# A change to a kernel

A Trainium2 kernel in raw Bass for eight cores. Each change is traced through the code before it is run; then its result is given, and at the end why.

## The inputs

From the reference program:

~~~python
kernel_name = 'mk_seq_postln_d1_jaxref_1024_8173a2'
def setup_inputs(seed: int = 0):
    np.random.seed(seed)
    _w = jnp.asarray
    def _L0_attn_setup():
        import jax, jax.numpy as jnp
        import numpy as np
        B, S, D_IN = (2, 2048, 1024)
        H, D_HEAD = (16, 64)
        key = jax.random.key(seed)
        k1, k2, k3 = jax.random.split(key, 3)
        x = jax.random.normal(k1, (B, S, D_IN), dtype=jnp.float32)
        kernel = jax.random.normal(k2, (3, H, D_IN, D_HEAD), dtype=jnp.float32) * np.float32(np.sqrt(2.0 / D_IN))
        WO = jax.random.normal(k3, (1, H * D_HEAD, D_IN), dtype=jnp.float32) * np.float32(np.sqrt(2.0 / (H * D_HEAD)))
        return {'x': x, 'kernel': kernel, 'WO': WO}
    _L0_attn_in = _L0_attn_setup()
    def _L0_ffn_setup():
        import jax, jax.numpy as jnp
        import numpy as np
        DIM = 1024
        def _reference_tuple_inner(x, W_r, W_k, W_v, mu_r, mu_k):
            B, T, C = x.shape
            x_prev = jnp.concatenate([jnp.zeros((B, 1, C), x.dtype), x[:, :-1, :]], axis=1)
            xr = mu_r * x + (1.0 - mu_r) * x_prev
            xk = mu_k * x + (1.0 - mu_k) * x_prev
            r = jax.nn.sigmoid(jnp.einsum('btc,dc->btd', xr, W_r))
            k = jnp.einsum('btc,dc->btd', xk, W_k)
            k_act = jnp.square(jax.nn.relu(k))
            out = r * jnp.einsum('btc,dc->btd', k_act, W_v)
            new_state = x[:, -1, :]
            return (out, new_state)
        key = jax.random.key(seed)
        ks = jax.random.split(key, 6)
        B, T, C = (8, 2048, DIM)
        x = jax.random.normal(ks[0], (B, T, C), dtype=jnp.float32)
        s = 1.0 / np.sqrt(C)
        W_r = jax.random.uniform(ks[1], (C, C), jnp.float32, -s, s)
        W_k = jax.random.uniform(ks[2], (C, C), jnp.float32, -s, s)
        W_v = jax.random.uniform(ks[3], (C, C), jnp.float32, -s, s)
        mu_r = jax.random.uniform(ks[4], (C,), jnp.float32)
        mu_k = jax.random.uniform(ks[5], (C,), jnp.float32)
        return {'x': x, 'W_r': W_r, 'W_k': W_k, 'W_v': W_v, 'mu_r': mu_r, 'mu_k': mu_k}
    _L0_ffn_in = _L0_ffn_setup()
    _d = {
        "L0_attn_x": _L0_attn_in["x"],
        "L0_attn_kernel": _L0_attn_in["kernel"],
        "L0_attn_WO": _L0_attn_in["WO"],
        "L0_ffn_W_r": _L0_ffn_in["W_r"],
        "L0_ffn_W_k": _L0_ffn_in["W_k"],
        "L0_ffn_W_v": _L0_ffn_in["W_v"],
        "L0_ffn_mu_r": _L0_ffn_in["mu_r"],
        "L0_ffn_mu_k": _L0_ffn_in["mu_k"],
    }
    _x0 = _d["L0_attn_x"]
    _d["L0_attn_x"] = jax.random.normal(jax.random.fold_in(jax.random.key(seed), 1), (16, 2048, 1024), dtype=_x0.dtype)
    del _x0
    return _d
~~~

## The kernel

This version passes the check below. Parts that the changes do not touch are left out, as marked.

~~~python
import contextlib
import numpy as np
import ml_dtypes
import concourse.bass as bass
import concourse.mybir as mybir
from concourse.bass_utils import run_bass_kernel_spmd
F32 = mybir.dt.float32
BF16 = mybir.dt.bfloat16
AF = mybir.ActivationFunctionType
ALU = mybir.AluOpType
D = 1024
S = 2048
NSEQ = 2
NCH = 8
QT = 512
NT = S // QT
NU = NSEQ * NT
NHP = 8
NKT = S // 128
NB = 64
JB = 8
NR = 6
VW = 192
YW = QT + 4
SCALE = 1.0 / 65536.0
EPS = 1e-5
WK, WV, WQ, WO, FR, FK, FV = range(7)
WEIGHT = {"K": WK, "V": WV, "Q": WQ, "WO": WO, "R": FR, "FK": FK, "FV": FV}
GROUPS = ("K", "V", "Q", "WO", "R", "FK", "FV", "ST")
SPLIT = (0, 1, 4, 5, 6, 7)
FULL = 2
def span(h):
    return (0, QT) if h == FULL else (h * 256, h * 256 + 256)
def parts_of(grp):
    kind = grp[0]
    if kind == "K":
        return [(kind, 2 * grp[2] + grp[4], grp[1])]
    if kind == "V":
        return [(kind, 2 * grp[2], grp[1]), (kind, 2 * grp[2] + 1, grp[1])]
    if kind == "ST":
        return []
    return [(kind, grp[2], grp[1], grp[3] if len(grp) > 3 else FULL)]
# ... lines 43 to 67 left out
def halves_of(grp):
    _, u, oc, h = grp
    return (FULL,) if u not in SPLIT else (0, 1) if h == FULL else (h,)
def pieces(h):
    return 8 if h == FULL else 4
def plan():
    order = []
    now = {"pe": 0.0, "act": 0.0, "dve": 0.0}
    at = {}
    part, bank_of = {}, {}
    bank, banks_used = [0.0, 0.0], [0]
    later = []
    side, chain = [], []
    def dve(ready, cost):
        now["dve"] = max(now["dve"], ready + 0.1) + cost
        return now["dve"]
    def act(ready, cost):
        now["act"] = max(now["act"], ready + 0.1) + cost
        return now["act"]
    def weight(grp):
        return 0.5 if grp[0] == "V" or len(grp) > 3 and grp[0] != "V" and grp[-1] != FULL and grp[0] != "K" else 1.0
    def quarter(s, q):
        if s == 0 and q == 0:
            out = []
            for tb in range(4):
                out += [("K", s, q, tb, 0), ("K", s, q, tb, 1)]
                if tb == 0:
                    out += [("Q", 0, 0), ("Q", 0, 1)]
                out += [("V", s, q, tb, tt) for tt in range(4)]
            return out
        return [("K", s, q, tb, i) for i in range(2) for tb in range(4)] + [
            ("V", s, q, tb, tt) for tb in range(4) for tt in range(4)]
# ... lines 100 to 117 left out
        elif kind in ("R", "FK"):
# ... lines 119 to 124 left out
        return max(at[x] for x in need)
    def out_of(tok):
        _, u, w, h, i = tok
        if w == 1 and (h != FULL or i % 2):
            p = i // 2 if h == FULL else i
            order.append(("OUT", u, h, p))
            if u < NU - 1:
                order.append(("XF", u + 1, p))
                at["XF", u + 1] = now["dve"] + 9.0
# ... lines 134 to 163 left out
    def piece(queue):
# ... lines 165 to 187 left out
        if kind == "R":
            bank[b] = act(now["pe"], 0.62 if short == 1 else 0.4)
            at[grp] = act(now["act"], 1.4 if short == 1 else 0.85)
        elif kind == "ST":
            at[grp] = bank[b] = now["pe"]
            if grp[3] == 1:
                norm(grp[1], grp[2], grp[4])
        else:
            free = 0.68 if short == 1 else 0.44
            cost = {"K": 0.0, "V": 0.0, "Q": 0.0, "WO": 0.95, "FK": 0.62, "FV": 1.55}[kind]
            if u == NU - 1:
                cost = {"FK": 0.7, "FV": 0.62}.get(kind, 0.0)
            bank[b] = dve(max(now["pe"], at["R", u, grp[2], grp[3]] if kind == "FV" else 0.0), free)
            now["dve"] += cost * (1.0 if short == 1 or kind == "V" else 0.65)
            at[grp] = now["dve"]
            if u == NU - 1 and kind in ("WO", "FV") and grp[2] % 2:
                order.append(("SQ", u, 0 if kind == "WO" else 1, grp[2] - 1, grp[3]))
                at[grp] = act(now["dve"], 1.3)
        if grp == ("Q", NT - 1, 7):
            order.append(("X", 1, NT - 1))
            at["X", 1, NT - 1] = now["pe"] + 13
        flush()
    def begun(queue):
        return bool(queue) and (0 < part.get(queue[0], 0) or queue[0][0] == "ST" and queue[0][3] == 1)
    def there(queue):
        if not queue:
            return False
        r = ready(queue[0])
        return r is not None and r <= now["pe"]
    def until(goal):
        while goal not in at:
            if any(tok == goal and all(x in at for x in need) for tok, need, _ in later):
                flush(goal)
                continue
            for queue in (chain, side):
                if begun(queue):
                    break
            else:
                queue = side if goal in side else chain
                if not queue or ready(queue[0]) is None:
                    flush(next(tok for tok, need, _ in later if all(x in at for x in need)))
                    continue
            piece(queue)
    waiting = []
    def product():
        u, b = waiting.pop(0)
        hp, j = divmod(b, JB)
        if j == 0:
            now["pe"] = max(now["pe"], at.get("pv", 0.0))
        now["pe"] = max(now["pe"], at["exp", u, b]) + 0.98
        order.append(("P", u, b))
        at["P", u, b] = now["pe"]
        if j == JB - 1:
            if hp:
                until(("NM", u, hp - 1))
            elif u:
                until(("NM", u - 1, 7))
            order.append(("N", u, hp))
            at["pv"] = dve(now["pe"], 1.4)
            at["rec", u, hp] = act(at["pv"], 1.85)
            need = [("rec", u, hp)]
            if u:
                need.append(("WO", u - 1, 7, 1 if u - 1 in SPLIT else FULL))
            later.append((("NM", u, hp), need, 1.4))
    order += [("init",)]
    for p in range(4):
        order.append(("XF", 0, p))
    at["XF", 0] = 0.0
    side += quarter(0, 0) + [("Q", 0, oc) for oc in (2, 3)]
    for q in (1, 2, 3):
        side += quarter(0, q)
        if q < 3:
            side += [("Q", 0, oc) for oc in (2 * q + 2, 2 * q + 3)]
    for u in range(NU):
        s, t = divmod(u, NT)
        nq = [("Q", u + 1, oc) for oc in range(8)] if u < NU - 1 else []
        if u == 3:
            for x in range(NT - 1):
                order.append(("X", 1, x))
                at["X", 1, x] = now["pe"] + 12 * (x + 1)
            side += quarter(1, 0) + nq[0:2] + quarter(1, 1) + nq[2:]
        elif u == 4:
# ... lines 270 to 272 left out
        for b in range(NB):
            hp, j = divmod(b, JB)
            if j == 0:
                until(("Q", u, hp))
# ... lines 277 to 282 left out
            done = 0.0
            end = at["exp", waiting[0][0], waiting[0][1]] if waiting else now["pe"]
            while True:
                flush()
# ... lines 287 to 291 left out
                elif there(chain):
                    queue = chain
                elif there(side) and (done < pace or early):
                    queue = side
                else:
                    break
                if not early and (done >= quota or queue is side and done >= max(pace, 1.0)):
                    break
                done += weight(queue[0])
# ... lines 301 to 307 left out
            if waiting:
                product()
            waiting.append((u, b))
            if b == 0 and u:
                chain += chain_of(u - 1)
# ... lines 313 to 321 left out
def ordinals(order):
    seen, n = {}, {}
    for tok in order:
        seen[tok[0]] = seen.get(tok[0], 0) + 1
        n[tok] = seen[tok[0]]
    return n
def banks(order):
    place, before, had = {}, {}, [None, None]
    turn = 0
    for tok in order:
# ... lines 332 to 340 left out
def weight_loads(order):
    first, last, end = {}, {}, {}
    for i, tok in enumerate(order):
# ... lines 344 to 349 left out
    for key, (begin, grp) in first.items():
# ... lines 351 to 355 left out
        for key, slot in zip(keys, slots):
            old = holds[slot]
            assert old is None or end[old] < begin
            holds[slot] = key
            loads[key] = (slot, old, last[old] if old else None, key[:2] not in seen, grp)
            seen.add(key[:2])
    return loads
def build_nc():
    nc = bass.Bass("TRN2", target_bir_lowering=False, dynamic_dma_scratch_size=8192)
    xT = nc.dram_tensor("xT", [NSEQ, D, S], F32, kind="ExternalInput")
    wts = nc.dram_tensor("wts", [7, 8, 128, 1024], F32, kind="ExternalInput")
    mus = nc.dram_tensor("mus", [128, 18], F32, kind="ExternalInput")
    outT = nc.dram_tensor("outT", [NSEQ, D, S], F32, kind="ExternalOutput")
    wsc = nc.dram_tensor("wsc", [7, 8, 128, 1024], BF16, kind="Internal")
    order = plan()
    n = ordinals(order)
    place, before = banks(order)
# ... lines 373 to 375 left out
    for key, (slot, old, after, fresh, grp) in loads.items():
        room.setdefault(after, []).append(key)
        begins.setdefault(grp, []).append(key)
        from_input[key] = (from_input[old] if old else 0) + fresh
        from_copy[key] = (from_copy[old] if old else 0) + (not fresh)
    with contextlib.ExitStack() as ctx:
        sbt = lambda name, shape, dt: ctx.enter_context(nc.sbuf_tensor(name, shape, dt))
        pst = lambda name, shape: ctx.enter_context(nc.psum_tensor(name, shape, F32))
        sem = lambda name: ctx.enter_context(nc.semaphore(name))
        KTB = sbt("ktb", [128, NHP * S], BF16)
        VTB = sbt("vtb", [128, NKT * NHP * VW], BF16)
        XTB = sbt("xtb", [128, NT * NCH * QT], BF16)
        WR = sbt("wr", [128, NR * 1024], BF16)
        QTB = sbt("qtb", [128, NCH * QT], BF16)
        PB = sbt("pb", [128, 2 * 2048], BF16)
        ABA = sbt("aba", [128, NCH * QT], BF16)
        XKA = sbt("xka", [128, NCH * QT], BF16)
        XRA = sbt("xra", [128, NCH * QT], BF16)
        RG = sbt("rg", [128, NCH * QT], BF16)
        Y1 = sbt("y1", [128, NCH * YW], F32)
        SA = [sbt("sa0", [128, QT], F32), sbt("sa1", [128, QT], F32)]
        SB = [sbt("sb0", [128, QT], F32), sbt("sb1", [128, QT], F32)]
        TA = [sbt("ta0", [128, QT], F32), sbt("ta1", [128, QT], F32)]
        TB = [sbt("tb0", [128, QT], F32), sbt("tb1", [128, QT], F32)]
        DN = sbt("dn", [128, QT], F32)
        SF = sbt("sf", [128, QT], F32)
        REST = sbt("rest", [128, 16], F32)
        SG = sbt("sg", [128, QT], F32)
        LNM = sbt("lnm", [128, QT], F32)
        RST = sbt("rst", [128, QT], F32)
        ONES = sbt("ones", [128, 128], BF16)
        MUS = sbt("musb", [128, 18], F32)
        SQ = [pst("psa", [128, 1024]), pst("psb", [128, 1024])]
        PVA = pst("pspva", [128, 512])
        PVB = pst("pspvb", [128, 512])
        BANK = [pst("psg0", [128, 512]), pst("psg1", [128, 512])]
        mus_in = sem("mus_in")
        x_in = [sem(f"x_in{t}") for t in range(NT)]
        xf_in = [sem(f"xf_in{p}") for p in range(4)]
        y_out = [sem(f"y_out{p}") for p in range(4)]
        wts_in = [sem(f"wts_in{i}") for i in range(NR)]
        wsc_in = [sem(f"wsc_in{i}") for i in range(NR)]
        wsc_out = [sem(f"wsc_out{i}") for i in range(NR)]
        mm_done = {kind: sem(f"{kind}_mm") for kind in GROUPS}
        S_mm, P_mm = sem("S_mm"), sem("P_mm")
        exp_done, R_ev, R_done = sem("exp_done"), sem("R_ev"), sem("R_done")
        rec_done, rstd_done, a_step = sem("rec_done"), sem("rstd_done"), sem("a_step")
        sq_done, scaled_done = sem("sq_done"), sem("scaled_done")
        const_set = sem("const_set")
        K_ev, V_ev, Q_ev, WO_ev = sem("K_ev"), sem("V_ev"), sem("Q_ev"), sem("WO_ev")
        FK_ev, kact_done, FV_ev = sem("FK_ev"), sem("kact_done"), sem("FV_ev")
        mean_ev, var_ev = sem("mean_ev"), sem("var_ev")
        pva_ev, pvb_ev, norm_done = sem("pva_ev"), sem("pvb_ev"), sem("norm_done")
        ysq_done, y2sq_done, apply_done = sem("ysq_done"), sem("y2sq_done"), sem("apply_done")
        mix_done, y2_done, v_step = sem("mix_done"), sem("y2_done"), sem("v_step")
        def ch(buf, k, c0=0, c1=QT):
            return buf[:, k * QT + c0:k * QT + c1]
        def y1c(j, c0=0, c1=QT, shift=0):
            return Y1[:, j * YW + 4 + c0 - shift:j * YW + 4 + c1 - shift]
        def ch2(buf, k, c0, c1):
            return bass.AP(buf, k * QT + c0, [[NCH * QT, 128], [QT, 2], [1, c1 - c0]])
        def y1c2(j, c0, c1, shift=0):
            return bass.AP(Y1, j * YW + 4 + c0 - shift, [[NCH * YW, 128], [YW, 2], [1, c1 - c0]])
        def twice(buf, c0, c1):
            return bass.AP(buf, c0, [[QT, 128], [0, 2], [1, c1 - c0]])
        def both(buf, w):
            return bass.AP(buf, 0, [[QT, 128], [w, 2], [1, w]])
        def k_act(u, oc, c0=0, c1=QT):
            return ch(XTB if u in SPLIT else XRA, oc, c0, c1)
        def freed(tok):
            kind = tok[0]
            if kind == "ST":
                return (mean_ev if tok[3] == 0 else var_ev), n["LN", tok[1], tok[2], tok[4]]
            ev = {"K": K_ev, "V": V_ev, "Q": Q_ev, "WO": WO_ev, "R": R_ev, "FK": FK_ev, "FV": FV_ev}
            return ev[kind], n[tok]
        with nc.Block() as block:
            @block.tensor
            def _(pe):
                def mm(out, lhsT, rhs, start, stop, tp=None):
                    return pe.matmul(out, lhsT, rhs, start=start, stop=stop, tile_position=tp,
                                     skip_group_check=True)
                for tok in order:
                    kind = tok[0]
                    if kind == "mm":
                        _, grp, k0, k1 = tok
                        kind = grp[0]
# ... lines 462 to 473 left out
                        wb = [loads[key][0] * 1024 for key in parts_of(grp)]
                        if kind == "K" or kind == "V":
                            _, s, q, tb, i = grp
                            if k0 == 0:
# ... lines 478 to 502 left out
                        else:
# ... lines 504 to 506 left out
                            if k0 == 0:
                                if kind == "Q":
                                    pe.wait_ge(x_in[u % NT], 16 * (u // NT + 1))
                                elif kind == "WO" and oc == 0:
                                    pe.wait_ge(norm_done, n["NM", u, NHP - 1])
                                elif kind in ("R", "FK") and oc == 0:
                                    for x in halves_of(grp):
# ... lines 514 to 516 left out
                            for k in range(k0, k1):
                                if kind == "Q":
                                    src = XTB[:, ((u % NT) * NCH + k) * QT:((u % NT) * NCH + k + 1) * QT]
                                elif kind == "FV":
                                    src = k_act(u, k, c0, c1)
                                else:
                                    src = ch({"WO": ABA, "R": XRA, "FK": XKA}[kind], k, c0, c1)
                                last = mm(out[:, 0:c1 - c0], WR[:, wb[0] + k * 128:wb[0] + (k + 1) * 128], src,
                                          k == 0, k == 7)
                        if k1 == 8:
                            last.then_inc(mm_done[kind], 1)
                    elif kind == "S":
                        _, u, b = tok
                        s, t = divmod(u, NT)
                        hp, j = divmod(b, JB)
                        if j == 0:
                            pe.wait_ge(Q_ev, n["Q", u, hp])
                        if t == 0 and j % 2 == 0:
                            pe.wait_ge(K_ev, n["K", s, hp // 2, j // 2, hp % 2])
                        for e in range(2):
                            if n[tok] > 1:
                                pe.wait_ge(exp_done, 2 * (n[tok] - 2) + e + 1)
                            c = hp * S + (2 * j + e) * 128
                            mm(SQ[e][:, 0:512], KTB[0:64, c:c + 128],
                               QTB[0:64, hp * QT:(hp + 1) * QT], True, True, tp=(0, 0))
                            mm(SQ[e][:, 512:1024], KTB[64:128, c:c + 128],
                               QTB[64:128, hp * QT:(hp + 1) * QT], True, True, tp=(64, 0)).then_inc(S_mm, 1)
                    elif kind == "P":
                        _, u, b = tok
                        s, t = divmod(u, NT)
                        hp, j = divmod(b, JB)
                        g = n["S", u, b]
                        if u == 0 and b == 0:
                            pe.wait_ge(const_set, 1)
                        pe.wait_ge(exp_done, 2 * g)
                        if j % 2 == 0 and t == 0:
                            pe.wait_ge(V_ev, n["V", s, hp // 2, j // 2, 3])
                        pb = ((g - 1) % 2) * 2048
                        heads = n["N", u, hp] - 1
                        for half, pv in ((0, PVA), (1, PVB)):
                            if j == 0 and heads:
                                pe.wait_ge(pvb_ev if half else pva_ev, heads)
                            for e in range(2):
                                kt = 2 * j + e
                                c = (kt * NHP + hp) * VW + 64 * half
                                last = mm(pv[:, :], VTB[:, c:c + 128],
                                          PB[:, pb + 1024 * e + 512 * half:pb + 1024 * e + 512 * half + 512],
                                          kt == 0, kt == NKT - 1)
                        last.then_inc(P_mm, 1)
            @block.scalar
            def _(act):
                step = 0
                act.wait_ge(mus_in, 16)
                for tok in order:
                    kind = tok[0]
                    if kind == "S":
                        g = n[tok]
                        pb = ((g - 1) % 2) * 2048
                        if g > 2:
                            act.wait_ge(P_mm, g - 2)
                        for e in range(2):
                            act.wait_ge(S_mm, 2 * (g - 1) + e + 1)
                            act.activation(PB[:, pb + 1024 * e:pb + 1024 * (e + 1)], SQ[e][:, :], AF.Exp,
                                           scale=SCALE).then_inc(exp_done, 1)
                    elif kind == "N":
                        i = n[tok] % 2
                        if n[tok] > 1:
                            act.wait_ge(norm_done, n[tok] - 1)
                        act.wait_ge(pva_ev, n[tok])
                        act.activation(DN[0:64, :], TA[i][64:128, :], AF.Ln)
                        act.wait_ge(pvb_ev, n[tok])
                        act.activation(DN[64:128, :], TB[i][0:64, :], AF.Ln).then_inc(a_step, 1)
                        step += 1
                        act.wait_ge(a_step, step)
                        act.activation(DN[:, :], DN[:, :], AF.Exp, scale=-1.0).then_inc(rec_done, 1)
                    elif kind == "LN":
                        _, u, w, h = tok
                        c0, c1 = span(h)
                        act.wait_ge(var_ev, n[tok])
                        act.activation(RST[:, c0:c1], RST[:, c0:c1], AF.Ln, bias=MUS[:, 16:17]).then_inc(a_step, 1)
                        step += 1
                        act.wait_ge(a_step, step)
                        act.activation(RST[:, c0:c1], RST[:, c0:c1], AF.Exp, scale=-0.5).then_inc(rstd_done, 1)
                    elif kind == "R":
                        _, u, oc, h = tok
                        act.wait_ge(mm_done["R"], n[tok])
                        if n[tok] > 1:
                            act.wait_ge(R_done, n[tok] - 1)
                        c0, c1 = span(h)
                        w = c1 - c0
                        act.activation(SG[:, 0:w], BANK[place[tok]][:, 0:w], AF.Exp, scale=-1.0).then_inc(R_ev, 1)
                        act.wait_ge(R_ev, n[tok])
                        act.activation(SG[:, 0:w], SG[:, 0:w], AF.Ln, bias=MUS[:, 17:18]).then_inc(a_step, 1)
                        step += 1
                        act.wait_ge(a_step, step)
                        act.activation(ch(RG, oc, c0, c1), SG[:, 0:w], AF.Exp, scale=-1.0).then_inc(R_done, 1)
                    elif kind == "SQ":
                        _, u, w, oc, h = tok
# ... lines 615 to 617 left out
                        else:
                            act.wait_ge(y2_done, n["FV", u, oc + 1, h])
                        act.activation(ch2(RG, oc, c0, c1), y1c2(oc, c0, c1), AF.Copy).then_inc(a_step, 1)
                        step += 1
                        act.wait_ge(a_step, step)
                        act.activation(ch2(XKA, oc, c0, c1), ch2(RG, oc, c0, c1), AF.Square).then_inc(sq_done, 1)
                    elif kind == "MX" and tok[1] == NU - 1:
                        _, u, to, h, i = tok
                        c0, c1 = span(h)
                        act.wait_ge(apply_done, n["AP", u, 0, h, i])
                        act.wait_ge(mix_done, n[tok] - 2)
                        for e in range(2):
                            j = 2 * i + e
                            col = j + (8 if to == "FK" else 0)
                            inst = act.activation(SB[n[tok] % 2][:, e * 256:e * 256 + 256], y1c(j, c0, c1), AF.Copy,
                                                  scale=MUS[:, col:col + 1])
                        inst.then_inc(scaled_done, 1)
            @block.vector
            def _(dve):
                steps = [0]
                def own(inst):
                    steps[0] += 1
                    inst.then_inc(v_step, 1)
                    return steps[0]
                def settle(at=None):
                    dve.wait_ge(v_step, steps[0] if at is None else at)
                last_mix = {tok[1]: tok for tok in order if tok[0] == "MX"}
                own(dve.memset(Y1[:, 0:4], 0.0))
                own(dve.memset(ONES[:, :], 1.0 / 1024.0))
                own(dve.memset(bass.AP(VTB, 64, [[NKT * NHP * VW, 128], [VW, NKT * NHP], [1, 64]]), 1.0))
                settle()
                dve.engine_nop().then_inc(const_set, 1)
                dve.wait_ge(mus_in, 16)
                own(dve.tensor_scalar(REST[:, :], MUS[:, 0:16], -1.0, 1.0, ALU.mult, ALU.add))
                settle()
                def squares(oc, h, done):
                    c0, c1 = span(h)
                    if h == FULL:
                        rg, xka, y = ch(RG, oc), ch(XKA, oc), y1c(oc)
                    else:
                        rg, xka, y = ch2(RG, oc - 1, c0, c1), ch2(XKA, oc - 1, c0, c1), y1c2(oc - 1, c0, c1)
                    own(dve.tensor_copy(rg, y))
                    settle()
                    dve.tensor_tensor(xka, rg, rg, ALU.mult).then_inc(done, 1 if h == FULL else 2)
                for tok in order:
                    kind = tok[0]
                    if kind == "K":
# ... lines 665 to 667 left out
                        if s:
                            dve.wait_ge(S_mm, 2 * n["S", NT - 1, hp * JB + JB - 1])
                        dve.tensor_copy(KTB[:, hp * S + tb * QT: hp * S + (tb + 1) * QT],
                                        BANK[place[tok]][:, :]).then_inc(K_ev, 1)
                    elif kind == "V":
                        _, s, q, tb, tt = tok
                        dve.wait_ge(mm_done["V"], n[tok])
                        if s:
                            dve.wait_ge(P_mm, n["P", NT - 1, (2 * q + 1) * JB + JB - 1])
                        elif tok == ("V", 0, 0, 0, 0):
                            dve.wait_ge(const_set, 1)
                        c = ((tb * 4 + tt) * NHP + 2 * q) * VW
                        src = BANK[place[tok]]
                        dve.tensor_copy(
                            bass.AP(VTB, c, [[NKT * NHP * VW, 128], [VW, 2], [128, 2], [1, 64]]),
                            src[:, 0:256].rearrange("p (a b c) -> p a b c", a=2, b=2)).then_inc(V_ev, 1)
                    elif kind == "Q":
                        _, u, oc = tok
                        dve.wait_ge(mm_done["Q"], n[tok])
                        if u:
                            dve.wait_ge(S_mm, 2 * n["S", u - 1, oc * JB + JB - 1])
                        dve.tensor_copy(ch(QTB, oc), BANK[place[tok]][:, :]).then_inc(Q_ev, 1)
                    elif kind == "N":
                        _, u, hp = tok
                        i = n[tok] % 2
                        dve.wait_ge(P_mm, n["P", u, hp * JB + JB - 1])
                        dve.tensor_copy(TA[i][:, :], PVA[:, :]).then_inc(pva_ev, 1)
                        dve.tensor_copy(TB[i][:, :], PVB[:, :]).then_inc(pvb_ev, 1)
                    elif kind == "NM":
                        _, u, hp = tok
                        i = n["N", u, hp] % 2
                        dve.wait_ge(rec_done, n["N", u, hp])
                        if u:
                            dve.wait_ge(mm_done["WO"], n["WO", u - 1, 7, 1 if u - 1 in SPLIT else FULL])
                        dve.tensor_tensor(ABA[0:64, hp * QT:(hp + 1) * QT], TA[i][0:64, :], DN[0:64, :], ALU.mult)
                        dve.tensor_tensor(ABA[64:128, hp * QT:(hp + 1) * QT], TB[i][64:128, :], DN[64:128, :],
                                          ALU.mult).then_inc(norm_done, 1)
                    elif kind == "WO":
                        _, u, oc, h = tok
                        c0, c1 = span(h)
                        dve.wait_ge(mm_done["WO"], n[tok])
                        if oc % 2 == 0 and h != 1:
                            dve.wait_ge(xf_in[oc // 2], 16 * (u + 1))
                        dve.tensor_tensor(y1c(oc, c0, c1), BANK[place[tok]][:, 0:c1 - c0], y1c(oc, c0, c1),
                                          ALU.add).then_inc(WO_ev, 1)
                        if u < NU - 1 and (oc % 2 or h == FULL):
                            dve.wait_ge(WO_ev, n[tok])
                            squares(oc, h, ysq_done)
                    elif kind == "LN":
# ... lines 717 to 722 left out
                        dve.wait_ge(mean_ev, n[tok])
                        own(dve.tensor_tensor(RST[:, c0:c1], LNM[:, c0:c1], LNM[:, c0:c1], ALU.mult))
                        settle()
                        dve.scalar_tensor_tensor(RST[:, c0:c1], RST[:, c0:c1], -1.0,
                                                 BANK[sq][:, o0:o0 + c1 - c0], ALU.mult, ALU.add).then_inc(var_ev, 1)
                    elif kind == "AP":
                        _, u, w, h, i = tok
                        c0, c1 = span(h)
                        if i == 0:
                            dve.wait_ge(rstd_done, n["LN", u, w, h])
                        if n[tok] > 2:
                            dve.wait_ge(apply_done, n[tok] - 2)
# ... lines 735 to 737 left out
                        else:
                            sa, y = both(sa, 256), y1c2(2 * i, c0, c1)
                            mean, rstd = twice(LNM, c0, c1), twice(RST, c0, c1)
                        own(dve.tensor_tensor(sa, y, mean, ALU.subtract))
                        settle()
                        dve.tensor_tensor(y, sa, rstd, ALU.mult).then_inc(apply_done, 1)
                    elif kind == "MX":
                        _, u, to, h, i = tok
                        c0, c1 = span(h)
                        out, col = (XRA, 0) if to == "R" else (XKA, 8)
                        if i == 0 and h != 1 and u % NT == 0 and to == ("FK" if u in SPLIT else "R"):
                            own(dve.memset(bass.AP(Y1, 3, [[NCH * YW, 128], [YW, 8], [1, 1]]), 0.0))
                            settle()
                        sb = SB[n[tok] % 2]
                        if u < NU - 1:
                            dve.wait_ge(apply_done, n["AP", u, 0, h, i])
                            if n[tok] > 2:
                                dve.wait_ge(mix_done, n[tok] - 2)
# ... lines 756 to 773 left out
                        if tok == last_mix.get(u):
                            own(inst)
                            settle()
                            inst = dve.tensor_copy(
                                bass.AP(Y1, 3, [[NCH * YW, 128], [YW, 8], [1, 1]]),
                                bass.AP(Y1, QT + 3, [[NCH * YW, 128], [YW, 8], [1, 1]]))
                        inst.then_inc(mix_done, 1)
                    elif kind == "FK":
                        _, u, oc, h = tok
                        c0, c1 = span(h)
                        src = BANK[place[tok]][:, 0:c1 - c0]
                        dve.wait_ge(mm_done["FK"], n[tok])
                        tmp = SF[:, 0:c1 - c0]
                        if n[tok] > 1:
                            dve.wait_ge(kact_done, n[tok] - 1)
                        if oc == 0:
                            dve.wait_ge(mix_done, n["MX", u, "FK", h, pieces(h) - 1])
                        dve.tensor_single_scalar(tmp, src, 0.0, ALU.max).then_inc(FK_ev, 1)
                        dve.wait_ge(FK_ev, n[tok])
                        dve.tensor_tensor(k_act(u, oc, c0, c1), tmp, tmp, ALU.mult).then_inc(kact_done, 1)
                    elif kind == "FV":
                        _, u, oc, h = tok
# ... lines 796 to 804 left out
                        dve.tensor_tensor(SF[:, 0:w], ch(RG, oc, c0, c1), BANK[place[tok]][:, 0:w],
                                          ALU.mult).then_inc(FV_ev, 1)
                        dve.wait_ge(FV_ev, n[tok])
                        dve.tensor_tensor(y1c(oc, c0, c1), SF[:, 0:w], y1c(oc, c0, c1), ALU.add).then_inc(y2_done, 1)
                        if u < NU - 1 and (oc % 2 or h == FULL):
                            dve.wait_ge(y2_done, n[tok])
                            squares(oc, h, y2sq_done)
            @block.sync
            def _(sp):
                def load(key):
                    slot, old, after, fresh, _ = loads[key]
                    sp.wait_ge(mm_done[old[0]], n[after])
                    if loads[old][3]:
                        sp.wait_ge(wsc_out[slot], 16 * from_input[old])
                    sp.dma_start(WR[:, slot * 1024:(slot + 1) * 1024],
                                 wsc[WEIGHT[key[0]], key[1], :, :]).then_inc(wsc_in[slot], 16)
                def keep(key):
                    slot = loads[key][0]
                    sp.wait_ge(wts_in[slot], 16 * from_input[key])
                    sp.dma_start(wsc[WEIGHT[key[0]], key[1], :, :],
                                 WR[:, slot * 1024:(slot + 1) * 1024]).then_inc(wsc_out[slot], 16)
                    stored[key[:2]] = (slot, 16 * from_input[key])
                stored = {}
                sp.dma_start(MUS[:, :], mus[:, :]).then_inc(mus_in, 16)
                for tok in order:
                    if tok[0] == "mm" and tok[2] == 0:
                        for key in begins.get(tok[1], []):
                            if loads[key][3]:
                                keep(key)
                    for key in room.get(tok, []):
                        if not loads[key][3]:
                            slot, value = stored[key[:2]]
                            sp.wait_ge(wsc_out[slot], value)
                            load(key)
            @block.gpsimd
            def _(pool):
                def x_tile(s, t):
                    return bass.AP(xT, s * D * S + t * QT, [[S, 128], [128 * S, 8], [1, QT]])
                def load_x(s, t):
                    if s:
                        pool.wait_ge(mm_done["K"], n["K", 0, 3, t, 1])
                        pool.wait_ge(mm_done["V"], n["V", 0, 3, t, 3])
                        pool.wait_ge(mm_done["Q"], n["Q", t, 7])
                        if t == 0:
                            pool.wait_ge(mm_done["FV"], n["FV", 1, 7, FULL])
                    pool.dma_start(bass.AP(XTB, t * NCH * QT, [[NT * NCH * QT, 128], [QT, 8], [1, QT]]),
                                   x_tile(s, t)).then_inc(x_in[t], 16)
                def load_w(key):
                    slot, old, after, fresh, _ = loads[key]
                    if old is not None:
                        pool.wait_ge(mm_done[old[0]], n[after])
                        if loads[old][3]:
                            pool.wait_ge(wsc_out[slot], 16 * from_input[old])
                    pool.dma_start(WR[:, slot * 1024:(slot + 1) * 1024],
                                   wts[WEIGHT[key[0]], key[1], :, :]).then_inc(wts_in[slot], 16)
                first = room[None]
                load_w(first[0])
                load_x(0, 0)
                for key in first[1:]:
                    load_w(key)
                for t in range(1, NT):
                    load_x(0, t)
                for tok in order:
                    kind = tok[0]
                    if kind == "X":
                        load_x(tok[1], tok[2])
                    elif kind == "XF":
                        _, u, p = tok
                        s, t = divmod(u, NT)
                        if u:
                            pool.wait_ge(y_out[p], 16 * u)
                        pool.dma_start(bass.AP(Y1, 2 * p * YW + 4, [[NCH * YW, 128], [YW, 2], [1, QT]]),
                                       bass.AP(xT, s * D * S + 2 * p * 128 * S + t * QT,
                                               [[S, 128], [128 * S, 2], [1, QT]])).then_inc(xf_in[p], 16)
                    elif kind == "OUT":
                        _, u, h, p = tok
                        s, t = divmod(u, NT)
                        c0, c1 = span(h)
                        pool.wait_ge(apply_done, n["AP", u, 1, h, 2 * p + 1 if h == FULL else p])
                        pool.dma_start(
                            bass.AP(outT, s * D * S + 2 * p * 128 * S + t * QT + c0, [[S, 128], [128 * S, 2], [1, c1 - c0]]),
                            y1c2(2 * p, c0, c1)).then_inc(y_out[p], 16)
                    for key in room.get(tok, []):
                        if loads[key][3]:
                            load_w(key)
                for p in range(4):
                    pool.wait_ge(y_out[p], 16 * (NU + 1))
    return nc
_NC_CACHE = [None]
def kernel(L0_attn_x, L0_attn_kernel, L0_attn_WO, L0_ffn_W_r, L0_ffn_W_k,
# ... lines 895 to 903 left out
    B = x.shape[0]
    ncore = 8
    def by_chunk(w):
        return np.ascontiguousarray(w.reshape(8, 128, 8, 128).transpose(2, 1, 0, 3)).reshape(8, 128, D)
# ... lines 908 to 933 left out
~~~

## The check

Each version is built for the chip and then run in the instruction-level simulator with its race detector on. The run must end, and the outputs must be finite and agree with the reference within bounds. A version can fail by a data race, a semaphore race, a deadlock, NaN or inf, wrong values, a read of memory that it has not written, or a refusal by the build. The simulator fills memory that was never written with NaN and refuses most reads of bytes that still belong to an earlier tile.

## Change 1, to the kernel above

~~~diff
--- before.py
+++ after.py
@@ -20,7 +20,7 @@
 NB = 64
 JB = 8
 NR = 6
-VW = 192
+VW = 128
 YW = QT + 4
 SCALE = 1.0 / 65536.0
 EPS = 1e-5
@@ -234,7 +234,7 @@
         hp, j = divmod(b, JB)
         if j == 0:
             now["pe"] = max(now["pe"], at.get("pv", 0.0))
-        now["pe"] = max(now["pe"], at["exp", u, b]) + 0.98
+        now["pe"] = max(now["pe"], at["exp", u, b]) + 0.85
         order.append(("P", u, b))
         at["P", u, b] = now["pe"]
         if j == JB - 1:
@@ -243,12 +243,12 @@
             elif u:
                 until(("NM", u - 1, 7))
             order.append(("N", u, hp))
-            at["pv"] = dve(now["pe"], 1.4)
-            at["rec", u, hp] = act(at["pv"], 1.85)
+            at["pv"] = dve(now["pe"], 0.7)
+            at["rec", u, hp] = act(now["pe"], 1.0) + 3.0
             need = [("rec", u, hp)]
             if u:
                 need.append(("WO", u - 1, 7, 1 if u - 1 in SPLIT else FULL))
-            later.append((("NM", u, hp), need, 1.4))
+            later.append((("NM", u, hp), need, 0.7))
     order += [("init",)]
     for p in range(4):
         order.append(("XF", 0, p))
@@ -396,18 +396,20 @@
         SA = [sbt("sa0", [128, QT], F32), sbt("sa1", [128, QT], F32)]
         SB = [sbt("sb0", [128, QT], F32), sbt("sb1", [128, QT], F32)]
         TA = [sbt("ta0", [128, QT], F32), sbt("ta1", [128, QT], F32)]
-        TB = [sbt("tb0", [128, QT], F32), sbt("tb1", [128, QT], F32)]
-        DN = sbt("dn", [128, QT], F32)
+        DN = [sbt("dn0", [128, QT], F32), sbt("dn1", [128, QT], F32)]
+        LD = sbt("ld", [128, 256], F32)
+        RC = [sbt("rc0", [128, 256], F32), sbt("rc1", [128, 256], F32)]
         SF = sbt("sf", [128, QT], F32)
         REST = sbt("rest", [128, 16], F32)
         SG = sbt("sg", [128, QT], F32)
         LNM = sbt("lnm", [128, QT], F32)
         RST = sbt("rst", [128, QT], F32)
         ONES = sbt("ones", [128, 128], BF16)
+        ONE = sbt("one", [128, 32], BF16)
         MUS = sbt("musb", [128, 18], F32)
         SQ = [pst("psa", [128, 1024]), pst("psb", [128, 1024])]
-        PVA = pst("pspva", [128, 512])
-        PVB = pst("pspvb", [128, 512])
+        PV = pst("pspv", [128, 512])
+        DS = pst("psds", [128, 512])
         BANK = [pst("psg0", [128, 512]), pst("psg1", [128, 512])]
         mus_in = sem("mus_in")
         x_in = [sem(f"x_in{t}") for t in range(NT)]
@@ -416,16 +418,17 @@
         wts_in = [sem(f"wts_in{i}") for i in range(NR)]
         wsc_in = [sem(f"wsc_in{i}") for i in range(NR)]
         wsc_out = [sem(f"wsc_out{i}") for i in range(NR)]
+        dn_in = [sem("dn_in0"), sem("dn_in1")]
         mm_done = {kind: sem(f"{kind}_mm") for kind in GROUPS}
         S_mm, P_mm = sem("S_mm"), sem("P_mm")
         exp_done, R_ev, R_done = sem("exp_done"), sem("R_ev"), sem("R_done")
-        rec_done, rstd_done, a_step = sem("rec_done"), sem("rstd_done"), sem("a_step")
+        ds_ev, rec_done, rstd_done, a_step = sem("ds_ev"), sem("rec_done"), sem("rstd_done"), sem("a_step")
         sq_done, scaled_done = sem("sq_done"), sem("scaled_done")
         const_set = sem("const_set")
         K_ev, V_ev, Q_ev, WO_ev = sem("K_ev"), sem("V_ev"), sem("Q_ev"), sem("WO_ev")
         FK_ev, kact_done, FV_ev = sem("FK_ev"), sem("kact_done"), sem("FV_ev")
         mean_ev, var_ev = sem("mean_ev"), sem("var_ev")
-        pva_ev, pvb_ev, norm_done = sem("pva_ev"), sem("pvb_ev"), sem("norm_done")
+        pv_ev, norm_done = sem("pv_ev"), sem("norm_done")
         ysq_done, y2sq_done, apply_done = sem("ysq_done"), sem("y2sq_done"), sem("apply_done")
         mix_done, y2_done, v_step = sem("mix_done"), sem("y2_done"), sem("v_step")
         def ch(buf, k, c0=0, c1=QT):
@@ -553,15 +556,24 @@
                             pe.wait_ge(V_ev, n["V", s, hp // 2, j // 2, 3])
                         pb = ((g - 1) % 2) * 2048
                         heads = n["N", u, hp] - 1
-                        for half, pv in ((0, PVA), (1, PVB)):
-                            if j == 0 and heads:
-                                pe.wait_ge(pvb_ev if half else pva_ev, heads)
-                            for e in range(2):
-                                kt = 2 * j + e
-                                c = (kt * NHP + hp) * VW + 64 * half
-                                last = mm(pv[:, :], VTB[:, c:c + 128],
-                                          PB[:, pb + 1024 * e + 512 * half:pb + 1024 * e + 512 * half + 512],
-                                          kt == 0, kt == NKT - 1)
+                        if j == 0 and heads:
+                            pe.wait_ge(pv_ev, heads)
+                            if heads > 1:
+                                pe.wait_ge(ds_ev, heads - 1)
+                        for e in range(2):
+                            kt = 2 * j + e
+                            for c in range(4):
+                                v = (kt * NHP + hp) * VW + 32 * c
+                                w = pb + 1024 * e + 512 * (c // 2)
+                                mm(PV[32 * c:32 * c + 32, :], VTB[:, v:v + 32], PB[:, w:w + 512],
+                                   kt == 0, kt == NKT - 1, tp=(0, 32 * c))
+                        d0 = 256 * (heads % 2)
+                        for e in range(2):
+                            kt = 2 * j + e
+                            for c in range(4):
+                                w = pb + 1024 * e + 256 * c
+                                last = mm(DS[32 * c:32 * c + 32, d0:d0 + 256], ONE[:, :], PB[:, w:w + 256],
+                                          kt == 0, kt == NKT - 1, tp=(0, 32 * c))
                         last.then_inc(P_mm, 1)
             @block.scalar
             def _(act):
@@ -579,16 +591,15 @@
                             act.activation(PB[:, pb + 1024 * e:pb + 1024 * (e + 1)], SQ[e][:, :], AF.Exp,
                                            scale=SCALE).then_inc(exp_done, 1)
                     elif kind == "N":
-                        i = n[tok] % 2
+                        d0 = 256 * ((n[tok] - 1) % 2)
+                        act.wait_ge(P_mm, n["P", tok[1], tok[2] * JB + JB - 1])
                         if n[tok] > 1:
-                            act.wait_ge(norm_done, n[tok] - 1)
-                        act.wait_ge(pva_ev, n[tok])
-                        act.activation(DN[0:64, :], TA[i][64:128, :], AF.Ln)
-                        act.wait_ge(pvb_ev, n[tok])
-                        act.activation(DN[64:128, :], TB[i][0:64, :], AF.Ln).then_inc(a_step, 1)
-                        step += 1
-                        act.wait_ge(a_step, step)
-                        act.activation(DN[:, :], DN[:, :], AF.Exp, scale=-1.0).then_inc(rec_done, 1)
+                            act.wait_ge(rec_done, n[tok] - 1)
+                        act.activation(LD[:, :], DS[:, d0:d0 + 256], AF.Ln).then_inc(ds_ev, 1)
+                        if n[tok] > 2:
+                            act.wait_ge(dn_in[n[tok] % 2], 8 * 16 * ((n[tok] - 1) // 2))
+                        act.wait_ge(ds_ev, n[tok])
+                        act.activation(RC[n[tok] % 2][:, :], LD[:, :], AF.Exp, scale=-1.0).then_inc(rec_done, 1)
                     elif kind == "LN":
                         _, u, w, h = tok
                         c0, c1 = span(h)
@@ -644,7 +655,7 @@
                 last_mix = {tok[1]: tok for tok in order if tok[0] == "MX"}
                 own(dve.memset(Y1[:, 0:4], 0.0))
                 own(dve.memset(ONES[:, :], 1.0 / 1024.0))
-                own(dve.memset(bass.AP(VTB, 64, [[NKT * NHP * VW, 128], [VW, NKT * NHP], [1, 64]]), 1.0))
+                own(dve.memset(ONE[:, :], 1.0))
                 settle()
                 dve.engine_nop().then_inc(const_set, 1)
                 dve.wait_ge(mus_in, 16)
@@ -678,9 +689,7 @@
                             dve.wait_ge(const_set, 1)
                         c = ((tb * 4 + tt) * NHP + 2 * q) * VW
                         src = BANK[place[tok]]
-                        dve.tensor_copy(
-                            bass.AP(VTB, c, [[NKT * NHP * VW, 128], [VW, 2], [128, 2], [1, 64]]),
-                            src[:, 0:256].rearrange("p (a b c) -> p a b c", a=2, b=2)).then_inc(V_ev, 1)
+                        dve.tensor_copy(VTB[:, c:c + 256], src[:, 0:256]).then_inc(V_ev, 1)
                     elif kind == "Q":
                         _, u, oc = tok
                         dve.wait_ge(mm_done["Q"], n[tok])
@@ -691,16 +700,17 @@
                         _, u, hp = tok
                         i = n[tok] % 2
                         dve.wait_ge(P_mm, n["P", u, hp * JB + JB - 1])
-                        dve.tensor_copy(TA[i][:, :], PVA[:, :]).then_inc(pva_ev, 1)
-                        dve.tensor_copy(TB[i][:, :], PVB[:, :]).then_inc(pvb_ev, 1)
+                        if n[tok] > 2:
+                            dve.wait_ge(norm_done, n[tok] - 2)
+                        dve.tensor_copy(TA[i][:, :], PV[:, :]).then_inc(pv_ev, 1)
                     elif kind == "NM":
                         _, u, hp = tok
-                        i = n["N", u, hp] % 2
-                        dve.wait_ge(rec_done, n["N", u, hp])
+                        g = n["N", u, hp]
+                        dve.wait_ge(dn_in[g % 2], 8 * 16 * ((g + 1) // 2))
+                        dve.wait_ge(pv_ev, g)
                         if u:
                             dve.wait_ge(mm_done["WO"], n["WO", u - 1, 7, 1 if u - 1 in SPLIT else FULL])
-                        dve.tensor_tensor(ABA[0:64, hp * QT:(hp + 1) * QT], TA[i][0:64, :], DN[0:64, :], ALU.mult)
-                        dve.tensor_tensor(ABA[64:128, hp * QT:(hp + 1) * QT], TB[i][64:128, :], DN[64:128, :],
+                        dve.tensor_tensor(ABA[:, hp * QT:(hp + 1) * QT], TA[g % 2][:, :], DN[g % 2][:, :],
                                           ALU.mult).then_inc(norm_done, 1)
                     elif kind == "WO":
                         _, u, oc, h = tok
@@ -824,9 +834,23 @@
                     sp.dma_start(wsc[WEIGHT[key[0]], key[1], :, :],
                                  WR[:, slot * 1024:(slot + 1) * 1024]).then_inc(wsc_out[slot], 16)
                     stored[key[:2]] = (slot, 16 * from_input[key])
-                stored = {}
+                def spread(u, hp):
+                    g = n["N", u, hp]
+                    sp.wait_ge(rec_done, g)
+                    if g > 2:
+                        sp.wait_ge(norm_done, g - 2)
+                    for c in range(4):
+                        for r in range(2):
+                            p0, w = 64 * (c // 2) + 32 * r, 256 * (c % 2)
+                            sp.dma_start(DN[g % 2][p0:p0 + 32, w:w + 256],
+                                         RC[g % 2][32 * c:32 * c + 32, :]).then_inc(dn_in[g % 2], 16)
+                stored, held = {}, []
                 sp.dma_start(MUS[:, :], mus[:, :]).then_inc(mus_in, 16)
                 for tok in order:
+                    if tok[0] == "N":
+                        held.append((tok[1], tok[2]))
+                    elif held and (tok[0] == "S" or tok == ("NM",) + held[0]):
+                        spread(*held.pop(0))
                     if tok[0] == "mm" and tok[2] == 0:
                         for key in begins.get(tok[1], []):
                             if loads[key][3]:
~~~

### Trace

1. The diff in order.
- `VW` 192 to 128: column strides in VTB.
- `plan`: costs of P, pv, rec and NM, so token order may shift.
- SBUF: TB goes; DN becomes a pair; LD, RC pair and ONE arrive. PSUM: PVA/PVB become PV and DS.
- Semaphores: `dn_in[2]`, `ds_ev` and `pv_ev` are new; `pva_ev` and `pvb_ev` go.
- PE "P": sixteen matmuls in 32-column tiles, into PV and one half of DS.
- ACT "N": Ln from DS to LD, Exp to RC.
- DVE: ONE memset, V copy, N copy, NM multiply.
- SP: `spread`, eight SBUF-to-SBUF DMAs per head pair.

2. Space. VTB falls from 16*8*192*2 = 49152 to 32768 bytes per partition. TB frees 4096. Added are 2048 (second DN), 1024 (LD), 2048 (RC) and 64 (ONE). SBUF shrinks. PSUM keeps eight banks: SQ four, PV one, DS one, BANK two.

3. V layout. For pair q, c = (kt*8+2q)*128 and 256 columns are written, covering head pairs 2q and 2q+1. The old rearrangement put 64 columns of each half at 0 and 128 within 192; now they lie at 0..63 and 64..127. PE reads `v = (kt*NHP+hp)*VW+32*c`: c=0,1 is half 0 with `w` offset 0, c=2,3 is half 1 with offset 512. PV rows 0..63 are half 0 and 64..127 half 1, as ABA expects.

4. Operands of the new matmuls. lhsT is [128,32], output partitions 32c, `tp=(0,32*c)`: the start partition is the column tile. The Trainium skill's page on PSUM allows different column tiles into one bank at disjoint partitions. The `start` at kt=0 clears a bank × quadrant; in PV each quadrant has one group. Does the `start` in DS spoil the other half? It clears bits, not data, and the other half's group is already complete. The values stay.

5. Denominator layout. DS rows 32c hold sums of PB columns 256c..256c+255, replicated on 32 rows. `spread` sends c=0 to DN rows 0..63, columns 0..255; c=1 to rows 0..63, columns 256..511; c=2 and c=3 to rows 64..127 likewise. All of DN is written, and the orientation is right.

6. Counts of `dn_in`. Eight DMAs add 128. NM at g=1 waits sem 1 for 128, g=2 sem 0 for 128, g=3 sem 1 for 256, g=64 sem 0 for 4096. ACT at n=3 waits sem 1 for 128 before overwriting RC[1], and at n=4 sem 0 for 128. Could batches mix on one semaphore? Batch g waits `norm_done` g-2, and that NM waited for the full count of batch g-2. Closed.

7. Removed waits. ACT's `norm_done` n-1 protected DN; DN is now written by SP after `norm_done` g-2. LD reuse waits `rec_done` n-1. TA[i] reuse waits `norm_done` n-2. NM waits `pv_ev` g, ordering its TA read. ABA keeps its WO wait. ONE is set before `const_set`, which the first P awaits.

8. Deadlock. `spread` runs on SP at the first S after N, or at NM of the same head. It needs `rec_done` g, which ACT gives after P_mm of that head, already earlier in the order. NM g-2 also precedes: `until(("NM", u, hp-1))` stands before N. The last pair is released at its NM. No cycle shows in the printed lines; the bodies of `flush` and `weight_loads` are partly left out, so a changed order's effect on its assertion is not judged.

9. PV handover. PE at j=0 waits `pv_ev` heads, so DVE has left the PV bank before the next head's first matmul. Closed.

10. DS handover. PE at j=0 waits `ds_ev` only to heads-1. First head pair: heads=0, d0=0, PE writes DS[:,0:256]. Second: heads=1, d0=256, only `pv_ev` ≥ 1 is awaited, with no `ds_ev`. Third: heads=2, d0=0, `ds_ev` ≥ 1. Middle, heads=30: `ds_ev` ≥ 29. Last, heads=63: `ds_ev` ≥ 62. So bytes are safe: the half being overwritten was read two heads back.

11. Is the bank safe? DS is [128,512] fp32, 2 KiB per partition: one bank. The two halves are the same bank and the same quadrants. ACT at N number 1 reads `DS[:, 0:256]` on all 128 partitions. PE at P of b=8 writes `DS[32c.., 256:512]` in every quadrant. The same PSUM page says a TensorE write and a ScalarE read in one bank × quadrant collide even at disjoint columns.

12. Does another wait order them? P of b=8 waits `exp_done` 2*9 = 18, from the Exp of S 8. `product()` pops the previous block before the current one is appended, so S of b=8 precedes P of b=7 and N in the order. ACT therefore does Exp of S 8 first, then N's Ln; 18 is reached before that Ln. `pv_ev` comes from DVE, which waits P_mm only. S 9's waits are `exp_done` 17 and 18, again before the Ln. `V_ev` does not involve this Ln. No chain leads from Ln number 1 to the DS matmuls of head 2.

13. In time: the Ln of 256 columns starts once P_mm is 8 and ACT is free, while PE passes S 9, awaits DVE's 512-column copy and runs eight PV matmuls first. The Ln may well end earlier, but nothing holds that. When Exp of S 8 ends late, P 8 starts close to the Ln. This makes the fault one of missing order rather than certain overlap, and it recurs at each of the 63 later head pairs.

14. Weighing. Layout, counts, slots and operands hold. The one open place is the DS bank, shared by ACT's Ln of head g and PE's DS matmuls of head g+1, with only `ds_ev` heads-1 between. A detector that judges a PSUM bank by ordering should report it at the second head pair; one that judges by bytes or actual overlap could let it through. The forecast is a PSUM bank conflict, with real doubt.

Verdict before the run: it fails with a data race (chance of passing: 42 in 100).

### Result

The version failed with a data race.

~~~text
PsumBankConflict: PSUM bank conflict (core 0): PE WRITE(psds) and the earlier Activation READ(psds) both use PSUM bank 5, partitions 0-31, and nothing orders them: the earlier instruction is Activation instruction #19 and engine PE is only synchronized with Activation instructions through #18.
Prior Instruction I-19062 : ACT Activation out=[dt.float32@ld_set:[[256, 128], [1, 256]]] in=[dt.float32@psds_set:[[512, 128], [1, 256]], 0, 1, 0] func=ActivationFunctionType.Ln  update:S[ds_ev]++1
Current Instruction I-566 :  PE Matmult out=[dt.float32@psds_set+256:[[512, 32], [1, 256]]] in=[dt.bfloat16@pb_set:[[4096, 128], [1, 256]], dt.bfloat16@one_set:[[32, 128], [1, 32]]] start_tensor_calc=True stop_tensor_calc=False tile_size=(128, 32) tile_position=(0, 0) 
~~~

## Trying a fix

Steps 10 to 12 found this fault. Activation instruction #19 is Ln number 1 on `psds`; PE instruction I-566 starts the second head pair at column 256. Its waits reach #18 only, the Exp of S 8. PE therefore needs `ds_ev` at `heads`, from `heads` equal to 1.

~~~diff
--- before.py
+++ after.py
@@ -559,6 +559,5 @@
                         if j == 0 and heads:
                             pe.wait_ge(pv_ev, heads)
-                            if heads > 1:
-                                pe.wait_ge(ds_ev, heads - 1)
+                            pe.wait_ge(ds_ev, heads)
                         for e in range(2):
                             kt = 2 * j + e
~~~

Ln number `heads` now completes before any matmul of the next head pair touches the DS bank, at all 63 handovers. That Ln waits for `P_mm` of the finished head and `rec_done` of the one before, both earlier in the order, so no cycle should arise. No space or count changes. The remaining risk is a second fault in the DMA path or in left-out lines that the old `norm_done` wait used to order. Chance of passing: 85 in 100.

The patched version passed the check.

The run confirms that PE's wait for `ds_ev` at `heads` is enough for the check; the patched version was not run on a chip. The patch cures the fault with more order than needed. The wait stands before the eight PV matmuls of that P block, which do not touch `DS`; it could stand just before the `DS` matmuls. The alternating halves of `DS` no longer buy any overlap with the Ln.

## Why change 1 failed

Two engines in one PSUM bank and quadrant must be ordered, whatever the columns. The rule comes from the message and the Trainium skill's PSUM page, which measured `PSUM_COLLISION` and wrong reads on a chip when such accesses overlap in time. Before the change DVE alone read `PVA` and `PVB`, PE waited `pva_ev` and `pvb_ev` for `heads`, and ACT's Ln read the SBUF copies `TA` and `TB`.

The trace in hindsight. The forecast was right. Steps 10 to 12 decided it, and they hold. Step 12's order of S 8 before P 7 rested partly on left-out lines where S is appended; the message agrees with it. Step 13's "recurs at each of the 63 later head pairs" is a guess: the token order between heads is left out, and a later bank wait on ACT's `R_ev` could order some of them. The doubt in step 14, whether the detector goes by bytes, is settled: it reported two disjoint column ranges. The patched version passed with the one wait raised to `heads`.

To carry over. When a change double-buffers inside one PSUM tensor, work out whether the halves share a 2 KiB bank and quadrant; if they do, every access by one engine must be ordered against every access by another engine to either half. Here the writer must wait for the latest read of either half, not only for the read of its own half.
